# A change to a kernel

A Trainium2 kernel in raw Bass. Each change is traced through the code before it is run; then its result is given, and at the end why.

## The inputs

The reference program's inputs, by name, type and shape:

~~~text
x: float32 [6250, 256]
src: int32 [106250]
dst: int32 [106250]
L0_gnn_W_gcn: float32 [256, 64]
L0_gnn_b_gcn: float32 [64]
L0_gnn_W_out: float32 [64, 256]
L0_gnn_b_out: float32 [256]
L0_mix_w_qkv: float32 [256, 768]
L0_mix_b_qkv: float32 [768]
L0_mix_kln_g: float32 [32]
L0_mix_kln_b: float32 [32]
L0_mix_vln_g: float32 [32]
L0_mix_vln_b: float32 [32]
L0_mix_w1: float32 [256, 256]
L0_mix_b1: float32 [256]
L0_mix_w2: float32 [256, 256]
L0_mix_b2: float32 [256]
L0_ffn_Wr: float32 [256, 8]
L0_ffn_br: float32 [8]
L0_ffn_W1: float32 [8, 256, 256]
L0_ffn_b1: float32 [8, 256]
L0_ffn_g1: float32 [8, 256]
L0_ffn_be1: float32 [8, 256]
L0_ffn_m1: float32 [8, 256]
L0_ffn_v1: float32 [8, 256]
L0_ffn_W2: float32 [8, 256, 256]
L0_ffn_b2: float32 [8, 256]
L0_ffn_g2: float32 [8, 256]
L0_ffn_be2: float32 [8, 256]
L0_ffn_m2: float32 [8, 256]
L0_ffn_v2: float32 [8, 256]
L0_ffn_Wo: float32 [8, 256, 256]
L0_ffn_bo: float32 [8, 256]
L1_gnn_W: float32 [256, 256]
L1_gnn_att_src: float32 [8, 32]
L1_gnn_att_dst: float32 [8, 32]
L1_gnn_bias: float32 [256]
L1_mix_w_qkv: float32 [256, 1536]
L1_mix_w_out: float32 [512, 256]
L1_mix_b_out: float32 [256]
L1_ffn_W_gat: float32 [256, 16]
L1_ffn_att_src: float32 [4, 4]
L1_ffn_att_dst: float32 [4, 4]
L1_ffn_b_gat: float32 [16]
L1_ffn_ln_gamma: float32 [16]
L1_ffn_ln_beta: float32 [16]
L1_ffn_W1: float32 [4, 256, 512]
L1_ffn_b1: float32 [4, 512]
L1_ffn_W2: float32 [4, 512, 256]
L1_ffn_b2: float32 [4, 256]
L1_ffn_edge_index: int32 [2, 131072]
~~~

## The kernel

This version passes the check below. Parts that the changes do not touch are left out, as marked.

~~~python
import math
from contextlib import ExitStack
import concourse.bass as bass
from concourse import mybir
F32 = mybir.dt.float32
BF16 = mybir.dt.bfloat16
I32 = mybir.dt.int32
U32 = mybir.dt.uint32
ALU = mybir.AluOpType
ACT = mybir.ActivationFunctionType
AXX = mybir.AxisListType.X
ENG = mybir.EngineType
P = 128
N = 6250
D = 256
C = D // P
W = -(-N // P)
NP = W * P
TPI = 7
ITER = W // TPI
TOK = TPI * P
HALF = TOK // 2
assert W % TPI == 0 and HALF <= 512
HEADS = 8
HC0 = 32
HC1 = 64
# ... lines 27 to 30 left out
GH, GC = 8, 32
GROW = GH * GC + GH
E0, E1 = 8, 4
HID1 = 512
FH, FC = 4, 4
FROW = FH * FC + FH
LN_EPS = 1e-5
# ... lines 38 to 62 left out
    def sb(self, name, shape, dt=F32):
        return self.ctx.enter_context(self.nc.sbuf_tensor(f"{self.tag}_{name}", shape, dt, side=self.side))
    def ps(self, name, shape, dt=F32):
        return self.ctx.enter_context(self.nc.psum_tensor(f"{self.tag}_{name}", shape, dt))
    def sem(self, name):
        self.sems.append(self.nc.alloc_semaphore(f"{self.tag}_{name}"))
        return self.sems[-1]
class Steps:
    def __init__(self, eng, sem, start=0):
        self.eng, self.sem, self.n = eng, sem, start
    def then(self, ins):
        ins.then_inc(self.sem, 1)
        self.n += 1
        self.eng.wait_ge(self.sem, self.n)
def rows(ap):
    return ap.rearrange("(c p) n -> p c n", p=P)
def spread(ap, n=P):
# ... lines 80 to 104 left out
class Norm:
    def __init__(self, f, R, sets=1, small=False):
        self.R, self.sets = R, sets
        self.stats = f.sb("stats", [P, TPI, 6])
        self.mv = f.sb("mv", [P, TPI, 2])
        self.var = f.sb("var", [P, TPI])
        self.std = f.sb("std", [P, TPI])
        self.rstd = f.sb("rstd", [P, TPI])
        if not small:
            self.xn = f.sb("xn", [P, TPI, D])
            self.xt = f.sb("xt", [P, sets * TPI, C, P])
        self.pt = f.ps("pt", [P, 2, 512])
        self.s_stat, self.s_mv, self.s_var, self.s_std, self.s_rstd = (
            f.sem(n) for n in ("stat", "mv", "var", "std", "rstd"))
        self.s_seen = f.sem("seen")
        self.s_xn, self.s_tp, self.s_xt, self.s_xr = (f.sem(n) for n in ("xn", "tp", "xt", "xr"))
    def statistics(self, v, i):
        for j in range(TPI):
            self.tile_statistics(v, i, j)
        self.aggregate(v, i)
# ... lines 125 to 133 left out
    def normalise(self, v, i):
        R = self.R
        v.wait_ge(self.s_std, i + 1)
        v.reciprocal(self.rstd[:, :], self.std[:, :]).then_inc(self.s_rstd, 1)
        v.wait_ge(self.s_rstd, i + 1)
        v.wait_ge(self.s_tp, TPI * i)
        for j in range(TPI):
            v.tensor_scalar(self.xn[:, j], xtile(R, TPI * i + j), self.mv[:, j, 0:1], self.rstd[:, j:j + 1],
                            ALU.subtract, ALU.mult).then_inc(self.s_xn, 1)
# ... lines 143 to 147 left out
    def scalar_root(self, a, i):
        a.wait_ge(self.s_var, i + 1)
        a.activation(self.std[:, :], self.var[:, :], ACT.Sqrt).then_inc(self.s_std, 1)
# ... lines 151 to 185 left out
        self.diag = f.sb("diag", [P, P])
# ... lines 187 to 193 left out
class Prelude:
    ROWS = 6
# ... lines 196 to 201 left out
    PAIRS = HALFKV // P
# ... lines 203 to 210 left out
        self.nc, self.R, self.A = nc, R, A
        self.GROUPS = Stage1.first()
        self.wkv = self.weights(R)
# ... lines 214 to 230 left out
        self.std = f.sb("std", [P, 2, 2 * HEADS])
# ... lines 232 to 237 left out
            f.sem(n) for n in ("st", "made", "hot", "sum", "acc", "zero", "one"))
        self.s_ahead, self.s_mask, self.s_node = f.sem("ahead"), f.sem("mask"), f.sem("node")
        self.s_rows = [f.sem(f"rows{b}") for b in range(self.ROWS)]
        self.s_xt = [f.sem(f"xt{k}") for k in range(self.XTB)]
        self.s_c, self.s_kvp, self.s_kc, self.s_sq, self.s_red, self.s_var, self.s_std, self.s_k1, self.s_kv = (
            f.sem(n) for n in ("c", "kvp", "kc", "sq", "red", "var", "std", "k1", "kv"))
# ... lines 244 to 293 left out
        R = self.R
# ... lines 295 to 332 left out
        R = self.R
# ... lines 334 to 357 left out
    def vector(self, v):
        R = self.R
        st = Steps(v, self.s_st)
# ... lines 361 to 385 left out
        def weigh(n):
# ... lines 387 to 392 left out
            per = HEADS // self.PAIRS
# ... lines 394 to 434 left out
class Front:
# ... lines 436 to 440 left out
    J = -(-GSLOTS // P)
# ... lines 442 to 444 left out
        self.nc, self.R, self.A = nc, R, A
        J = self.J
        assert self.HALVES * self.BAT == GB and self.TILE_AT >= 1
        self.nm = Norm(f, R, self.SETS, small=True)
        self.wkv = Prelude.weights(R)
        at = C * Prelude.KV
        self.nm.xn = Prelude.store(R, at, TPI * D).rearrange("p (j d) -> p j d", j=TPI)
        at += TPI * D
        self.nm.xt = Prelude.store(R, at, self.SETS * TPI * C * P).rearrange("p (j c t) -> p j c t", j=self.SETS * TPI, c=C)
# ... lines 454 to 460 left out
        self.lo = f.sb("lo", [P, GB], BF16)
        self.hi = f.sb("hi", [P, GB], BF16)
# ... lines 463 to 470 left out
        self.std = f.sb("dstd", [P, W])
        self.wext = f.sb("wext", [P, C, GCN])
        self.gsum = f.sb("gsum", [P, C, 2 * HEADS])
# ... lines 474 to 487 left out
        self.one = f.sb("one", [P, W])
# ... lines 489 to 491 left out
        self.slot = f.sb("slot", [P, J])
        self.cmp = f.sb("cmp", [P, J, W - 1])
        self.mul = f.sb("mul", [P, J, W - 1])
        self.win = f.sb("win", [P, J])
# ... lines 496 to 498 left out
        self.win_i = f.sb("win_i", [P, J], I32)
# ... lines 500 to 506 left out
            f.sem(n) for n in ("st", "loaded", "cut", "signed", "cleared"))
# ... lines 508 to 510 left out
        self.s_w, self.s_kv, self.s_ep, self.s_ec, self.s_tab, self.s_xa = (
            f.sem(n) for n in ("w", "kv", "ep", "ec", "tab", "xa"))
        self.s_out = [f.sem(f"out{k}") for k in range(self.TABS)]
# ... lines 514 to 527 left out
    def sync(self, s):
        A, R, nm = self.A, self.R, self.nm
        s.dma_start(self.di[:, :], A.gdst_t).then_inc(self.s_loaded, 16)
        s.dma_start(self.si[:, :], A.gsrc_t).then_inc(self.s_loaded, 16)
        for i in range(ITER):
            lo, hi = TPI * i, min(TPI * (i + 1), W - 1)
# ... lines 534 to 546 left out
        with self.nc.allow_non_contiguous_dma(reason="one number per slot, once"):
# ... lines 548 to 564 left out
        R, nm = self.R, self.nm
# ... lines 566 to 572 left out
        R, nm = self.R, self.nm
# ... lines 574 to 619 left out
    def scalar(self, a):
        R, nm = self.R, self.nm
# ... lines 622 to 632 left out
        def normalise(i, j):
            if i >= ITER:
                return
            n = TPI * i + j
            a.wait_ge(nm.s_rstd, i + 1)
            if i:
                a.wait_ge(nm.s_tp, n - TPI + 1)
            a.activation(nm.xn[:, j], R.X[:, n, :], ACT.Identity, bias=R.less[:, n:n + 1],
                         scale=nm.rstd[:, j:j + 1]).then_inc(nm.s_xn, 1)
# ... lines 642 to 679 left out
    def vector(self, v):
        R, nm, J, last = self.R, self.nm, self.J, W - 1
        st = Steps(v, self.s_st)
# ... lines 683 to 694 left out
        def statistics(i):
            v.wait_ge(self.s_x[i], 32 if i == ITER - 1 else 16)
            nm.statistics(v, i)
# ... lines 698 to 720 left out
        def centred(c):
            G, hd = 2 * HEADS, HC0
            w3 = self.wkv[:, c, :].rearrange("p (g e) -> p g e", g=G)
# ... lines 724 to 763 left out
        def slots():
            blk, win, off, mul = self.blk[:, :], self.win[:, :], self.off[:, :], self.mul[:, :, :]
            for k, total in enumerate((blk, win)):
                st.then(v.tensor_tensor(mul, self.cmp[:, :, :], self.gaps[:, k, 1:W].unsqueeze(1).to_broadcast([P, J, last]),
                                        ALU.mult))
                st.then(v.tensor_reduce(total, mul, AXX, ALU.add))
            st.then(v.tensor_scalar(blk, blk, order[:, 0, 0:1], None, ALU.add))
            st.then(v.tensor_tensor(blk, blk, self.slot[:, :], ALU.add))
            st.then(v.tensor_scalar(win, win, order[:, 2, 0:1], None, ALU.add))
            st.then(v.tensor_scalar(self.blk_i[:, :], blk, float(GB - 1), None, ALU.min))
            st.then(v.tensor_copy(self.win_i[:, :], win))
            st.then(v.tensor_scalar(off, blk, float(GB), -float(1 << 22), ALU.is_ge, ALU.mult))
            st.then(v.scalar_tensor_tensor(off, win, float(P), off, ALU.mult, ALU.add))
            v.sem_inc(self.s_tabbed, 1)
        def split():
            for j in range(J):
                v.wait_ge(self.s_gath[j], 16)
                v.tensor_scalar(self.srcf[:, j], self.pair[:, j, :, 0], float(N - 1), None, ALU.min).then_inc(self.s_split, 1)
                v.tensor_scalar(self.dstf[:, j], self.pair[:, j, :, 1], self.off[:, j:j + 1], None, ALU.subtract)\
                    .then_inc(self.s_split, 1)
            v.wait_ge(self.s_split, 2 * J)
            v.tensor_copy(self.dstb[:, :, :], self.dstf[:, :, :]).then_inc(self.s_short, 1)
        def put(j):
            if j >= J:
                return
            v.wait_ge(self.s_turned, j + 1)
            v.tensor_copy(R.gsrc[:, j * P:(j + 1) * P], self.pt[:, j % 2, 0:P]).then_inc(self.s_put, 1)
            v.tensor_copy(R.gdst[:, j * P:(j + 1) * P], self.pt[:, j % 2, P:2 * P]).then_inc(self.s_put, 1)
# ... lines 792 to 859 left out
def block_mask(g, st, tile, width):
    st.then(g.memset(tile[:, :], 1.0))
    v = tile[:, :].rearrange("p (g e) -> p g e", e=width)
    n = P // width
    st.then(g.affine_select(out=v, in_=v, compare_op=ALU.is_ge, fill=0.0, base=0,
                            pattern=[[-width, n], [0, width]], channel_multiplier=1))
    st.then(g.affine_select(out=v, in_=v, compare_op=ALU.is_ge, fill=0.0, base=width - 1,
                            pattern=[[width, n], [0, width]], channel_multiplier=-1))
def fold0(nc, R, A):
    with Phase(nc, "fold0") as f:
        diag, wqt, w1, bq, b1 = R.ahead.diag, R.ahead.wqt, R.ahead.w1, R.ahead.bq, R.ahead.b1
# ... lines 871 to 912 left out
def xtile(R, n):
    return R.X[:, bass.ds(n, 1), :].rearrange("p a d -> p (a d)")
class RouterSort:
    LOG, FREE = 17, 10
    SUB = [(k, b) for k in range(1, LOG + 1) for b in range(k - 1, -1, -1)]
    FIRST = FREE * (FREE + 1) // 2
    PIECE = 8
    UNIT1 = 1 + -(-FIRST // PIECE)
    COUNT0 = UNIT1 + 3 * (LOG - FREE)
    COUNTS = 8
# ... lines 923 to 925 left out
        self.nc, self.R, self.A = nc, R, A
# ... lines 927 to 933 left out
        self.s_rec, self.s_part, self.s_step, self.s_piece, self.s_back, self.s_cnt, self.s_out = (
            f.sem(n) for n in ("srec", "spart", "sstep", "spiece", "sback", "scnt", "sout"))
    @classmethod
    def span(cls, u):
        if u < cls.UNIT1:
            lo = cls.PIECE * (u - 1)
            return max(lo, 0), max(min(lo + cls.PIECE, cls.FIRST), 0)
        k, part = divmod(u - cls.UNIT1, 3)
        lo = cls.FIRST + sum(cls.FREE + n for n in range(1, k + 1))
# ... lines 943 to 1022 left out
    def vector(self, v, st, u, part):
# ... lines 1024 to 1033 left out
        elif self.COUNT0 <= u < self.TOTAL:
            lo = 1 + self.COUNTS * (u - self.COUNT0)
# ... lines 1036 to 1042 left out
        if u < self.COUNT0 and part == 3:
            v.sem_inc(self.s_piece, 1)
# ... lines 1045 to 1047 left out
class Stage1:
    ROWS = 5
    HOTS = 3
    PAIRS = -(-TPI // 2)
# ... lines 1052 to 1063 left out
    def groups(cls, u):
        mark, at = cls.need(0), 0
        for n in range(1, ITER):
            end = E0 * (n - 1) + 6
            if u < end:
                lo = mark + (cls.need(n) - mark) * (u - at) // (end - at)
# ... lines 1070 to 1073 left out
    def share(cls, u, k):
        lo, hi = cls.groups(u)
# ... lines 1076 to 1081 left out
    def uses(self):
        def coming(n, what, count):
            return [(what, n, k) for k in range(count)]
        PAIRS = self.PAIRS
        out = coming(0, "mix", 4) + coming(0, "ht", 2) + coming(0, "y", PAIRS) + coming(0, "xt", PAIRS)
        out += coming(0, "lg", 1)
        for c in range(ITER):
            more = c + 1 < ITER
            for e in range(E0):
                su = self.sorting(c, e)
                turn = RouterSort.turns(su)
# ... lines 1093 to 1105 left out
    def __init__(self, f, nc, R, A):
        self.nc, self.R, self.A = nc, R, A
        self.GROUPS = self.need(ITER - 1)
        self.acc = R.gacc
        PAIRS = self.PAIRS
# ... lines 1111 to 1137 left out
        self.var = f.sb("var", [P, TPI])
        self.std = f.sb("std", [P, TPI])
        self.rstd = f.sb("rstd", [P, TPI])
        self.xn = f.sb("xn", [P, TPI, D])
# ... lines 1142 to 1146 left out
        self.h1 = f.sb("h1", [P, C, TOK])
        self.h2 = f.sb("h2", [P, C, TOK])
        self.pe = f.ps("pe", [P, 2, 512])
        self.ph = f.ps("ph", [P, 3, 512])
        self.po = f.ps("po", [P, 2, 2, D])
        self.side = f.ps("side", [P, 512])
        self.s_w = [f.sem(f"w{e}") for e in range(E0)]
        self.s_st, self.s_bn, self.s_bnr, self.s_scaled, self.s_made, self.s_cnt = (
            f.sem(n) for n in ("st", "bn", "bnr", "scaled", "made", "cnt"))
        self.s_rows = [f.sem(f"rows{b}") for b in range(self.ROWS)]
# ... lines 1157 to 1159 left out
        self.s_hf, self.s_nd, self.s_ndr, self.s_hr = (f.sem(n) for n in ("hf", "nd", "ndr", "hr"))
        self.s_bs, self.s_mv, self.s_var, self.s_std, self.s_xn = (f.sem(n) for n in ("bs", "mv", "var", "std", "xn"))
# ... lines 1162 to 1167 stand in the diff
        for what, n, k in self.uses():
            if what == "y":
# ... lines 1170 to 1179 left out
    FIRST = {("mix", 0): ("ph", 0, None), ("mix", 1): ("ph", 1, None), ("mix", 2): ("ph", 2, None),
             ("mix", 3): ("side", 0, None), ("ht", 0): ("pe", 0, None), ("ht", 1): ("pe", 1, None),
             ("y", 0): ("po", 0, None), ("y", 1): ("po", 1, None), ("y", 2): ("ph", 0, ("mix", 0)),
# ... lines 1183 to 1206 left out
        A, R = self.A, self.R
# ... lines 1208 to 1221 left out
    def pool(self, g):
        self.sort.pool(g)
        for q in range(self.GROUPS):
            b = q % self.ROWS
            if q >= self.ROWS:
                g.wait_ge(self.s_sum, q - self.ROWS + 1)
            for u in range(GROUP):
                t = GROUP * (self.first() + q) + u
                g.indirect_dma_start(self.rows[:, b, u, :], None, self.R.tab0,
                                     bass.IndirectOffsetOnAxis(self.R.gsrc[:, t:t + 1], 0)).then_inc(self.s_rows[b], 16)
    def tensor(self, t):
        R = self.R
# ... lines 1234 to 1242 left out
        def edges(q):
            b = q % self.ROWS
            t.wait_ge(self.s_hot, q + 1)
            t.wait_ge(self.s_rows[b], 16 * GROUP * (q // self.ROWS + 1))
# ... lines 1247 to 1253 left out
        def mix(n, q):
# ... lines 1255 to 1262 left out
            if q == 3:
                t.wait_ge(self.s_side, self.at["mix", n, 3] + 1)
                t.sem_inc(self.s_mixed, 1)
# ... lines 1266 to 1282 left out
        def turn_rows(n, k):
            take("xt", n, k)
            t.wait_ge(self.s_xn, TPI * n + self.pair(k)[-1] + 1)
# ... lines 1286 to 1406 left out
    def scalar(self, a):
# ... lines 1408 to 1457 left out
        a.activation(self.scale[:, :, :], self.scale[:, :, :], ACT.Sqrt).then_inc(self.s_bnr, 1)
# ... lines 1459 to 1501 left out
    def vector(self, v):
        R = self.R
        st = Steps(v, self.s_st)
        sst = Steps(v, self.sort.s_step)
        win = {}
        def x(n, j):
            return R.X[:, bass.ds(win[n][j], 1), :].rearrange("p a d -> p (a d)")
# ... lines 1509 to 1532 left out
        def gather_sums(n, done):
# ... lines 1534 to 1543 left out
            v.sem_inc(self.s_nd, 1)
        def finish_sums(n):
# ... lines 1546 to 1552 left out
            v.sem_inc(self.s_hr, 1)
        def take_rest(n):
            for k in range(self.PAIRS):
# ... lines 1556 to 1559 left out
                for j in self.pair(k):
                    v.wait_ge(self.s_x, 2 * TPI * n + j + 1)
                    v.bn_stats(self.stats[:, j], x(n, j)).then_inc(self.s_bs, 1)
        def aggregate(n):
            v.wait_ge(self.s_bs, TPI * (n + 1))
            for j in range(TPI):
                v.bn_aggr(self.mv[:, j], self.stats[:, j]).then_inc(self.s_mv, 1)
            v.wait_ge(self.s_mv, TPI * (n + 1))
            v.tensor_scalar(self.var[:, :], self.mv[:, :, 1], LN_EPS, None, ALU.add).then_inc(self.s_var, 1)
        def deviation(n):
            v.wait_ge(self.s_std, n + 1)
# ... lines 1571 to 1573 left out
        def normalise(n, k):
            for j in self.pair(k):
                v.tensor_scalar(self.xn[:, j], x(n, j), self.mv[:, j, 0:1], self.rstd[:, j:j + 1], ALU.subtract,
                                ALU.mult).then_inc(self.s_xn, 1)
        wide = self.mx[:, :].unsqueeze(2).to_broadcast([P, TPI, E0])
        def take_logits(n):
            arrived("lg", n, 0)
            v.tensor_tensor(self.lg[:, :, :], self.side[:, 0:TPI * E0].rearrange("p (j e) -> p j e", e=E0),
                            self.br[:, :].unsqueeze(1).to_broadcast([P, TPI, E0]), ALU.add).then_inc(self.s_lr, 1)
# ... lines 1583 to 1585 left out
            v.sem_inc(self.s_lg, 1)
        def weigh_gates(n):
# ... lines 1588 to 1603 left out
            v.sem_inc(self.s_gate, 1)
        def add_bias(n, k):
            arrived("bo", n, k)
            before = E0 * n + k + (k < 2)
            for j in self.pair(k):
                v.wait_ge(self.s_a, TPI * before + j + 1)
                v.tensor_tensor(x(n, j), x(n, j), self.side[:, (j - 2 * k) * D:(j - 2 * k + 1) * D], ALU.add)\
                    .then_inc(self.s_x, 1)
        def weighted(c, e, k):
            unit = E0 * c + e
# ... lines 1614 to 1619 left out
            for j in self.pair(k):
                if e >= 1:
# ... lines 1622 to 1627 stand in the diff
        st.then(v.tensor_scalar(scale[:, :, :], bn[:, :, 4, :], BN_EPS, None, ALU.add))
        v.sem_inc(self.s_bn, 1)
        gather_sums(0, 0)
        v.wait_ge(self.s_bnr, 1)
        st.then(v.reciprocal(scale[:, :, :], scale[:, :, :]))
        st.then(v.tensor_tensor(scale[:, :, :], scale[:, :, :], bn[:, :, 1, :], ALU.mult))
        st.then(v.tensor_tensor(shift[:, :, :], bn[:, :, 0, :], bn[:, :, 3, :], ALU.subtract))
        st.then(v.tensor_tensor(shift[:, :, :], shift[:, :, :], scale[:, :, :], ALU.mult))
        st.then(v.tensor_tensor(shift[:, :, :], shift[:, :, :], bn[:, :, 2, :], ALU.add))
        v.sem_inc(self.s_scaled, 1)
# ... lines 1638 to 1651 left out
        for k in range(self.PAIRS):
            normalise(0, k)
        take_logits(0)
        for c in range(ITER):
            more = c + 1 < ITER
            for e in range(E0):
                unit = E0 * c + e
# ... lines 1659 to 1663 left out
                    gather_sums(c + 1, self.share(unit, 0).stop)
                if e == 7 and more:
# ... lines 1666 to 1671 stand in the diff
                if e == 7 and more:
                    aggregate(c + 1)
# ... lines 1674 to 1680 left out
                for k in range(self.PAIRS):
# ... lines 1682 to 1685 left out
                    if e == 7 and more:
                        normalise(c + 1, k)
# ... lines 1688 to 1690 left out
                if su == self.sort.KEEP:
                    v.wait_ge(self.s_side, self.at["sum", 0, 0] + 1)
# ... lines 1693 to 1698 stand in the diff
        self.nc, self.R = nc, R
        J = self.J
        self.si = f.sb("qsi", [P, W], I32)
        self.bi = f.sb("qbi", [P, W], I32)
# ... lines 1703 to 1709 left out
        self.named = f.sb("qnamed", [1, 2, W], I32)
        self.one = f.sb("qone", [P, W])
        self.ends = f.sb("qends", [P, W])
        self.gaps = f.sb("qgaps", [P, 2, W])
        self.slot_i = f.sb("qslot_i", [P, J], I32)
        self.slot = f.sb("qslot", [P, J])
        at = C * Stage2.KV + 2 * J * P
        self.cmp, self.mul = (Stage2.store(R, at + k * J * (W - 1), J * (W - 1)).rearrange("p (j w) -> p j w", j=J)
                              for k in range(2))
        self.win = f.sb("qwin", [P, J])
# ... lines 1720 to 1726 stand in the diff
        at = C * Stage2.KV
        self.srcf, self.dstf = (Stage2.store(R, at + k * J * P, J * P).rearrange("p (j e) -> p j e", e=P) for k in range(2))
# ... lines 1729 to 1733 left out
        self.po = f.ps("qpo", [P, 512])
        (self.s_made, self.s_step, self.s_keyed, self.s_columns, self.s_moved, self.s_ordered, self.s_tabbed, self.s_cut,
         self.s_split, self.s_turned, self.s_put, self.s_out, self.s_short) = (f.sem(n) for n in (
# ... lines 1737 to 1739 left out
    def pool(self, g):
        g.iota(self.slot_i[:, :], pattern=[[P, self.J]], base=0, channel_multiplier=1).then_inc(self.s_made, 1)
        g.memset(self.one[:, :], 1.0).then_inc(self.s_made, 1)
        g.wait_ge(self.s_tabbed, 1)
        for j in range(self.J):
            g.indirect_dma_start(self.edge[:, j], None, self.R.fkeys,
                                 bass.IndirectOffsetOnAxis(self.blk_i[:, j:j + 1], 0)).then_inc(self.s_gath[j], 16)
    def keys(self, v, st):
        R, row, last = self.R, self.row, W - 1
# ... lines 1749 to 1759 left out
        v.sem_inc(self.s_keyed, 1)
    def ranks(self, v, st):
# ... lines 1762 to 1766 left out
        v.sem_inc(self.s_moved, 1)
    def places(self, v, st):
        order, last, J = self.order, W - 1, self.J
# ... lines 1770 to 1773 left out
        st.then(v.tensor_tensor_scan(self.ends[:, :], self.one[:, :], order[:, 1, :], 0.0, ALU.mult, ALU.add))
        st.then(v.tensor_tensor(order[:, 0, :], order[:, 0, :], self.ends[:, :], ALU.subtract))
        st.then(v.tensor_tensor(order[:, 0, :], order[:, 0, :], order[:, 1, :], ALU.add))
        st.then(v.tensor_tensor(self.gaps[:, 0, 1:W], order[:, 0, 1:W], order[:, 0, 0:last], ALU.subtract))
        st.then(v.tensor_tensor(self.gaps[:, 1, 1:W], order[:, 2, 1:W], order[:, 2, 0:last], ALU.subtract))
        st.then(v.tensor_tensor(self.cmp[:, :, :], self.ends[:, 0:last].unsqueeze(1).to_broadcast([P, J, last]),
                                self.slot[:, :].unsqueeze(2).to_broadcast([P, J, last]), ALU.is_le))
    def slots(self, v, st):
        order, last, J = self.order, W - 1, self.J
        blk, win, off, mul = self.blk[:, :], self.win[:, :], self.off[:, :], self.mul[:, :, :]
        for k, total in enumerate((blk, win)):
            st.then(v.tensor_tensor(mul, self.cmp[:, :, :], self.gaps[:, k, 1:W].unsqueeze(1).to_broadcast([P, J, last]),
                                    ALU.mult))
            st.then(v.tensor_reduce(total, mul, AXX, ALU.add))
# ... lines 1788 to 1798 stand in the diff
            if j >= 2:
                v.wait_ge(self.s_split, 2 * (j - 1))
            v.tensor_scalar(self.srci[:, j % 2], self.edge[:, j], SPAN - 1, None, ALU.bitwise_and).then_inc(self.s_cut, 1)
            v.tensor_scalar(self.dsti[:, j % 2], self.edge[:, j], SBITS, SPAN - 1, ALU.arith_shift_right,
                            ALU.bitwise_and).then_inc(self.s_cut, 1)
            v.wait_ge(self.s_cut, 2 * j + 2)
            v.tensor_scalar(self.srcf[:, j], self.srci[:, j % 2], float(N - 1), None, ALU.min).then_inc(self.s_split, 1)
            v.tensor_scalar(self.dstf[:, j], self.dsti[:, j % 2], self.off[:, j:j + 1], None, ALU.subtract)\
                .then_inc(self.s_split, 1)
# ... lines 1808 to 1815 stand in the diff
    def columns(self, t):
        t.wait_ge(self.s_keyed, 1)
        for k in range(3):
            t.transpose(self.pc[0:W, k * P:(k + 1) * P], self.row[:, k, :], self.R.ident[:, :])
        t.transpose(self.pc[0:W, 3 * P:4 * P], self.key[:, :], self.R.ident[:, :]).then_inc(self.s_columns, 1)
    def ordered(self, t):
        t.wait_ge(self.s_moved, 1)
        for k in range(3):
# ... lines 1824 to 1829 stand in the diff
            t.wait_ge(self.s_put, 2 * (j - 1))
# ... lines 1831 to 1846 stand in the diff
    KV = 2 * HEADS * HC1
    with Phase(nc, "tab1") as f:
        nm = Norm(f, R)
# ... lines 1850 to 1852 left out
        gsum = f.sb("gsum", [P, C, 2 * HEADS])
        gmax = f.sb("gmax", [P, GH])
        pext = f.ps("pext", [P, 2, 512])
# ... lines 1856 to 1861 stand in the diff
            @block.sync
            def _(s):
                s.dma_start(wext[:, :, 0:GH * GC], rows(A.gat_w)).then_inc(s_w, 16)
                for k, row in enumerate((A.gat_src, A.gat_dst)):
                    s.dma_start(att[:, k, :], spread(row)).then_inc(s_w, 16)
                s.dma_start(wkv, rows(A.m1_kv)).then_inc(s_kv, 16)
                for i in range(ITER):
                    for j in range(TPI):
                        n = TPI * i + j
# ... lines 1871 to 1883 stand in the diff
            def _(g):
                rt.pool(g)
                g.wait_ge(s_gm, 1)
                g.partition_all_reduce(R.gmaxa[:, :], gmax[:, :], P, bass.bass_isa.ReduceOp.max)
# ... lines 1888 to 1895 stand in the diff
                        st.then(v.tensor_tensor(wa[:, :], wext[:, c, 0:GH * GC], att[:, k, :], ALU.mult))
                        o = GH * GC + k * GH
                        st.then(v.tensor_reduce(wext[:, c, o:o + GH], wa[:, :].rearrange("p (h c) -> p h c", h=GH),
                                                AXX, ALU.add))
                v.sem_inc(s_ready, 1)
                qst = Steps(v, rt.s_step)
# ... lines 1902 to 1928 stand in the diff
            @block.scalar
            def _(a):
                def taken(i, j):
                    n = TPI * i + j
# ... lines 1933 to 1947 stand in the diff
            @block.tensor
            def _(t):
                nm.tensor(t, 0, 0)
                for i in range(ITER):
                    for j in range(TPI):
# ... lines 1953 to 1957 left out
                        if n >= 2:
                            t.wait_ge(s_ec, 2 * (n - 1))
# ... lines 1960 to 1965 left out
                        if (i, j) == (0, 3):
# ... lines 1967 to 1978 stand in the diff
    HOTT = 3
# ... lines 1980 to 1984 left out
    KV = 2 * HEADS * HC1
    HALFKV = KV // 2
    FEAT = GH * GC
    PAIRS = HALFKV // P
# ... lines 1989 to 1997 left out
    def __init__(self, f, nc, R, A):
        self.nc, self.R, self.A = nc, R, A
        self.wkv = self.weights(R)
# ... lines 2001 to 2015 left out
        self.diag = f.sb("diag", [P, P])
# ... lines 2017 to 2029 left out
        self.lm = self.sq[:, 0:W * GH].rearrange("p (w h) -> p w h", h=GH)
# ... lines 2031 to 2033 left out
        self.var = f.sb("var", [P, HEADS])
        self.std = f.sb("std", [P, HEADS])
        self.rs = f.sb("rs", [P, HEADS])
        self.po = f.ps("po", [P, self.BANKS, 512])
# ... lines 2038 to 2043 left out
        self.s_st, self.s_count, self.s_lm, self.s_d0, self.s_e0, self.s_a0, self.s_zero = (
            f.sem(n) for n in ("st", "count", "lm", "d0", "e0", "a0", "zero"))
        self.s_rows = [f.sem(f"rows{b}") for b in range(self.ROWS)]
# ... lines 2047 to 2051 left out
        self.s_fw, self.s_mask, self.s_kvs, self.s_bd, self.s_pm, self.s_m1, self.s_pw = (
            f.sem(n) for n in ("fw", "mask", "kvs", "bd", "pm", "m1", "pw"))
        self.s_weff, self.s_row, self.s_mix, self.s_mixed = (f.sem(n) for n in ("weff", "row", "mix", "mixed"))
        self.s_xt = [f.sem(f"xt{k}") for k in range(self.XTB)]
        self.s_kvp, self.s_kc, self.s_sq, self.s_var, self.s_std, self.s_k1, self.s_kv = (
            f.sem(n) for n in ("kvp", "kc", "sq", "var", "std", "k1", "kv"))
# ... lines 2058 to 2069 left out
    def sync(self, s):
        def dst_rows(q):
# ... lines 2072 to 2074 left out
            s.dma_start(self.bc[:, q % self.BCB], spread(row)).then_inc(self.s_bc[q % self.BCB], 16)
# ... lines 2076 to 2082 left out
        for q in range(self.GROUPS):
# ... lines 2084 to 2093 left out
            if q == self.FOLD:
                s.wait_ge(self.s_kvp, 2 * W)
# ... lines 2096 to 2104 stand in the diff
                t = GROUP * q + u
                g.indirect_dma_start(self.rows[:, b, u, :], None, self.R.tab1,
                                     bass.IndirectOffsetOnAxis(self.R.gsrc[:, t:t + 1], 0)).then_inc(self.s_rows[b], 16)
    def tensor(self, t):
        R = self.R
        def scores(q):
            if q >= self.GROUPS:
                return
            near = placed(t, [self.adl[:, bass.ds(w, 1), :, :].rearrange("p a k h -> p (a k h)")
                              for w in self.windows(ENG.PE, q)])
            t.wait_ge(self.s_tt, q + 1)
            if q == 0:
                t.wait_ge(self.s_lm, 1)
# ... lines 2118 to 2198 left out
    def scalar(self, a):
        R = self.R
# ... lines 2201 to 2218 left out
        def weight(q):
# ... lines 2220 to 2225 left out
            a.activation(self.rows[:, q % self.ROWS, :, self.FEAT:GROW], self.d[:, q % 2], ACT.Exp).then_inc(self.s_ex, 1)
        def keys_taken(n, half):
# ... lines 2228 to 2230 left out
            if half == 0 and n >= 2:
                a.wait_ge(self.s_var, n - 1)
# ... lines 2233 to 2241 left out
        def root(n):
            a.wait_ge(self.s_var, n + 1)
            a.activation(self.std[:, :], self.var[:, :], ACT.Sqrt).then_inc(self.s_std, 1)
# ... lines 2245 to 2249 left out
        a.activation(R.gat[:, :, self.FEAT:GROW], self.z0[:, :, :], ACT.Exp).then_inc(self.s_e0, 1)
# ... lines 2251 to 2262 left out
    def vector(self, v):
        R = self.R
        st = Steps(v, self.s_st)
# ... lines 2266 to 2299 left out
        def own_edges(q):
            lo, hi = GROUP * q, min(GROUP * q + GROUP, W)
# ... lines 2302 to 2362 left out
        adst, low, lm, z0 = R.adl[:, :, 0:GH], R.adl[:, :, GH:2 * GH], self.lm[:, :, :], self.z0[:, :, :]
# ... lines 2364 to 2397 left out
def router_table(nc, R, A):
    FX = FH * FC
    EXT = FX + 2 * FH
    with Phase(nc, "rtab") as f:
        nm = Norm(f, R, ITER, small=True)
        nm.xn = f.sb("xn", [P, TPI, D])
        nm.xt = R.gat[:, :, 0:D].rearrange("p w (c t) -> p w c t", c=C)
# ... lines 2405 to 2417 left out
        with nc.Block() as block:
# ... lines 2419 to 2514 left out
            def _(a):
                def normalise(i, j):
                    if i >= ITER:
                        return
                    n = TPI * i + j
                    a.wait_ge(nm.s_rstd, i + 1)
                    if i:
                        a.wait_ge(nm.s_tp, n - TPI + 1)
                    a.activation(nm.xn[:, j], R.X[:, n, :], ACT.Identity, bias=less[:, j:j + 1],
                                 scale=nm.rstd[:, j:j + 1]).then_inc(nm.s_xn, 1)
# ... lines 2525 to 2554 left out
class Stage3:
    ROWS = 10
# ... lines 2557 to 2566 left out
    LAST = 2
# ... lines 2568 to 2575 left out
        self.nc, self.R, self.A, self.out = nc, R, A, out
# ... lines 2577 to 2592 left out
        self.lm = f.sb("lm", [P, W, FH])
# ... lines 2594 to 2607 left out
        self.po = f.ps("po", [P, self.SUMB, 512])
        self.pad = f.ps("pad", [P, GROUP, PARTS, 2 * FH])
        self.px = f.ps("px", [P, 2, 512])
        self.py = f.ps("py", [P, 2, 512])
        self.s_st, self.s_count, self.s_lm, self.s_d0, self.s_e0, self.s_a0, self.s_bias = (
            f.sem(n) for n in ("st", "count", "lm", "d0", "e0", "a0", "bias"))
# ... lines 2614 to 2620 left out
        self.s_h, self.s_g, self.s_y, self.s_take, self.s_x, self.s_out = (
            f.sem(n) for n in ("h", "g", "y", "take", "x", "out"))
        self.s_var, self.s_std, self.s_sc, self.s_soft = (f.sem(n) for n in ("var", "std", "sc", "soft"))
        self.plan()
    def plan(self):
# ... lines 2626 to 2648 left out
        for g in range(Q):
            for what, pair, k in self.steps[g]:
# ... lines 2651 to 2655 left out
                if g < self.ready[self.judge(u)] + 2:
                    used = [self.place[x] for x in self.kept if self.ready[self.judge(x[0])] + 1 + self.SHARES >= g]
                    slot = next(x for x in range(W) if x not in used)
# ... lines 2659 to 2836 left out
    def vector(self, v):
# ... lines 2838 to 2979 left out
        v.sem_inc(self.s_col, 1)
        for q in range(4):
            one_hot(q)
        adst, low, lm, z0 = R.rdst[:, :, 0:FH], R.rdst[:, :, FH:2 * FH], self.lm[:, :, :], self.z0[:, :, :]
# ... lines 2984 to 2992 left out
        v.sem_inc(self.s_lm, 1)
        st.then(v.scalar_tensor_tensor(z0, z0, 0.2, z0, ALU.mult, ALU.max))
        v.tensor_tensor(z0, z0, lm, ALU.subtract).then_inc(self.s_d0, 1)
# ... lines 2996 to 3038 left out
    def sync(self, s):
        A, R = self.A, self.R
        def dst_rows(q):
# ... lines 3042 to 3046 left out
            s.dma_start(self.bc[:, q % self.BCB], spread(row)).then_inc(self.s_bc[q % self.BCB], 16)
# ... lines 3048 to 3054 left out
        def finished(u):
# ... lines 3056 to 3059 left out
            for j in range(full):
                s.dma_start(whole[:, bass.ds(ws[j], 1), :], R.X[:, bass.ds(ws[j], 1), :]).then_inc(self.s_out, 16)
            if full < n:
                s.dma_start(self.out[(W - 1) * P:N, :], R.X[0:N - (W - 1) * P, W - 1, :]).then_inc(self.s_out, 16)
# ... lines 3064 to 3071 left out
        s.wait_ge(self.s_out, 16 * W)
class Shared:
    pass
def build(nc, A, out):
    R = Shared()
    R.tab0 = nc.dram_tensor("tab0", [NP, GPAD], BF16).ap()
    R.tab1 = nc.dram_tensor("tab1", [NP, GROW], F32).ap()
# ... lines 3079 to 3082 left out
    R.wdram = nc.dram_tensor("wdram", [16 * P], I32).ap()
# ... lines 3084 to 3088 left out
    with Phase(nc, "all") as f, ExitStack() as late:
# ... lines 3090 to 3101 left out
        with Phase(nc, "graph") as g:
            R.gstart = g.sb("gstart", [P, W])
            R.nsrc = g.sb("nsrc", [P, W])
            R.gsrc = g.sb("gsrc", [P, GT], U32)
# ... lines 3106 to 3111 stand in the diff
                    R.kvsum = kv.sb("sum", [P, 512])
                    R.less = kv.sb("less", [P, W])
                    R.more = kv.sb("more", [P, W])
                    R.brow = kv.sb("brow", [PARTS, 2 * HEADS * HC0], BF16)
# ... lines 3116 to 3193 left out
~~~

## The check

Each version is built for the chip and then run in the instruction-level simulator with its race detector on. The run must end, and the outputs must be finite and agree with the reference within bounds. A version can fail by a data race, a semaphore race, a deadlock, NaN or inf, wrong values, a read of memory that it has not written, or a refusal by the build. The simulator fills memory that was never written with NaN and refuses most reads of bytes that still belong to an earlier tile.

## Change 1, to the kernel above

~~~diff
--- before.py
+++ after.py
@@ -1162,6 +1162,9 @@
         self.s_lr, self.s_lg, self.s_ex, self.s_gate, self.s_total = (
             f.sem(n) for n in ("lr", "lg", "ex", "gate", "total"))
         self.s_h, self.s_g, self.s_o, self.s_a = (f.sem(n) for n in ("h", "g", "o", "a"))
+        self.last_stats = f.sb("lstats", [P, TPI, 6])
+        self.last_mv = f.sb("lmv", [P, TPI, 2])
+        self.s_ls, self.s_lm, self.s_lk = (f.sem(n) for n in ("ls", "lm", "lk"))
         self.sort = RouterSort(f, nc, R, A)
         self.at = {u: k for k, u in enumerate(self.uses())}
         self.free, acts = [], 0
@@ -1622,6 +1625,19 @@
                     v.wait_ge(self.s_a, TPI * (unit - 1) + j + 1)
                 v.scalar_tensor_tensor(x(c, j), self.po[:, q % 2, j - 2 * k, :], self.gate[:, c % 2, j, e:e + 1], x(c, j),
                                        ALU.mult, ALU.add).then_inc(self.s_a, 1)
+        def final_statistics(n):
+            v.wait_ge(self.s_a, TPI * E0 * (n + 1))
+            for j in range(TPI):
+                v.bn_stats(self.last_stats[:, j], x(n, j)).then_inc(self.s_ls, 1)
+            v.wait_ge(self.s_ls, TPI * (n + 1))
+            if n:
+                v.wait_ge(self.s_lk, TPI * n)
+            for j in range(TPI):
+                v.bn_aggr(self.last_mv[:, j], self.last_stats[:, j]).then_inc(self.s_lm, 1)
+            v.wait_ge(self.s_lm, TPI * (n + 1))
+            for j in range(TPI):
+                v.tensor_copy(R.spread[:, bass.ds(win[n][j], 1), :].rearrange("p a d -> p (a d)"), self.last_mv[:, j])\
+                    .then_inc(self.s_lk, 1)
         st.then(v.tensor_tensor(self.wout[GCN:GCOL, :], self.wout[GCN:GCOL, :], self.b2[GCN:GCOL, :], ALU.add))
         v.sem_inc(self.s_made, 1)
         scale, shift, bn = self.scale, self.shift, self.bn
@@ -1666,6 +1682,8 @@
                     take_rest(c + 1)
                 if su is not None:
                     self.sort.vector(v, sst, su, 0)
+                if e == 6 and c:
+                    final_statistics(c - 1)
                 add_edges(self.share(unit, 1))
                 if e == 6 and more:
                     finish_sums(c + 1)
@@ -1693,6 +1711,7 @@
                     v.tensor_copy(R.fstart[:, :], self.side[:, 0:W]).then_inc(self.s_total, 1)
                 if e == 7 and more:
                     take_logits(c + 1)
+        final_statistics(ITER - 1)
 class RouterTables:
     J = -(-(-(-(FSLOTS + TURN) // P) * P) // P)
     def __init__(self, f, nc, R):
@@ -1720,7 +1739,8 @@
         self.blk = f.sb("qblk", [P, J])
         self.off = f.sb("qoff", [P, J])
         self.blk_i = f.sb("qblk_i", [P, J], U32)
-        self.win_i = f.sb("qwin_i", [P, J], I32)
+        self.win_i = f.sb("qwin_i", [J, P], I32)
+        self.s_wins, self.s_wint, self.s_wini = (f.sem(n) for n in ("qwins", "qwint", "qwini"))
         self.edge = f.sb("qedge", [P, J, P], I32)
         self.srci = f.sb("qsrci", [P, 2, P], I32)
         self.dsti = f.sb("qdsti", [P, 2, P], I32)
@@ -1788,11 +1808,14 @@
         st.then(v.tensor_scalar(blk, blk, order[:, 0, 0:1], None, ALU.add))
         st.then(v.tensor_tensor(blk, blk, self.slot[:, :], ALU.add))
         st.then(v.tensor_scalar(win, win, order[:, 2, 0:1], None, ALU.add))
+        v.sem_inc(self.s_wins, 1)
         st.then(v.tensor_scalar(self.blk_i[:, :], blk, float(FB - 1), None, ALU.min))
-        st.then(v.tensor_copy(self.win_i[:, :], win))
         st.then(v.tensor_scalar(off, blk, float(FB), -float(1 << 22), ALU.is_ge, ALU.mult))
         st.then(v.scalar_tensor_tensor(off, win, float(P), off, ALU.mult, ALU.add))
         v.sem_inc(self.s_tabbed, 1)
+    def named_windows(self, v):
+        v.wait_ge(self.s_wint, 1)
+        v.tensor_copy(self.win_i[:, :], self.po[0:self.J, 2 * P:3 * P]).then_inc(self.s_wini, 1)
     def split(self, v, js):
         for j in js:
             v.wait_ge(self.s_gath[j], 16)
@@ -1808,8 +1831,8 @@
         if js[-1] == self.J - 1:
             v.wait_ge(self.s_split, 2 * self.J)
             v.tensor_copy(self.dstb[:, :, :], self.dstf[:, :, :]).then_inc(self.s_short, 1)
-    def put(self, v):
-        for j in range(self.J):
+    def put(self, v, js):
+        for j in js:
             v.wait_ge(self.s_turned, j + 1)
             v.tensor_copy(self.src_ix[:, j * P:(j + 1) * P], self.pt[:, j % 2, 0:P]).then_inc(self.s_put, 1)
             v.tensor_copy(self.dst_rel[:, j * P:(j + 1) * P], self.pt[:, j % 2, P:2 * P]).then_inc(self.s_put, 1)
@@ -1824,6 +1847,9 @@
             t.matmul(self.po[:, k * W:(k + 1) * W], self.col[0:W, k, :], self.move[0:W, :], start=True, stop=True)
         t.matmul(self.po[0:1, 3 * W:4 * W], self.rank[0:W, 0:1], self.R.ident[0:W, 0:W], start=True, stop=True)\
             .then_inc(self.s_ordered, 1)
+    def turn_windows(self, t):
+        t.wait_ge(self.s_wins, 1)
+        t.transpose(self.po[0:self.J, 2 * P:3 * P], self.win[:, :], self.R.ident[:, :]).then_inc(self.s_wint, 1)
     def turn(self, t, j):
         t.wait_ge(self.s_split, 2 * (j + 1))
         if j >= 2:
@@ -1831,16 +1857,17 @@
         t.transpose(self.pt[:, j % 2, 0:P], self.srcf[:, j], self.R.ident[:, :])
         t.transpose(self.pt[:, j % 2, P:2 * P], self.dstf[:, j], self.R.ident[:, :]).then_inc(self.s_turned, 1)
     def sync_slots(self, s):
-        s.wait_ge(self.s_tabbed, 1)
-        with self.nc.allow_non_contiguous_dma(reason="one number per slot, once"):
-            s.dma_start(self.R.wdram[0:self.J * P].rearrange("(j p) -> p j", p=P), self.win_i[:, :]).then_inc(self.s_out, 16)
+        s.wait_ge(self.s_wini, 1)
+        s.dma_start(self.R.wdram[0:self.J * P].rearrange("(j p) -> j p", p=P), self.win_i[:, :]).then_inc(self.s_out, 16)
         s.dma_start(self.R.named, self.named[0:1, :, :].rearrange("a k w -> a (k w)")).then_inc(self.s_out, 16)
-    def sync_edges(self, s):
+    def sync_rows(self, s):
         s.wait_ge(self.s_short, 1)
         s.dma_start(self.R.drowr.rearrange("(j p) e -> p j e", p=P), self.dstb[:, :, :]).then_inc(self.s_out, 16)
+    def sync_edges(self, s):
         s.wait_ge(self.s_put, 2 * self.J)
         s.dma_start(self.R.rsrcd, self.src_ix[:, :]).then_inc(self.s_out, 16)
         s.dma_start(self.R.rdreld, self.dst_rel[:, :]).then_inc(self.s_out, 16)
+    def sync_done(self, s):
         s.wait_ge(self.s_out, 16 * 5)
 def table1(nc, R, A):
     EXT = GROW + GH
@@ -1856,6 +1883,9 @@
         s_w, s_kv, s_st, s_ready, s_ep, s_ec, s_out, s_gm = (
             f.sem(n) for n in ("w", "kv", "st", "ready", "ep", "ec", "out", "gm"))
         s_xd = [f.sem(f"xd{j}") for j in range(TPI)]
+        var = f.sb("wvar", [P, W])
+        std = rstd = var
+        LAST = TPI - 3
         wkv = Stage2.weights(R)
         rt = RouterTables(f, nc, R)
         with nc.Block() as block:
@@ -1871,13 +1901,19 @@
                         s.wait_ge(nm.s_xt, n + 1)
                         s.dma_start(R.xtd[n:n + 1, :, :].rearrange("a p d -> p (a d)"),
                                     nm.xt[:, j].rearrange("p c t -> p (c t)")).then_inc(s_xd[j], 16)
-                    s.wait_ge(s_ec, 2 * TPI * (i + 1))
-                    s.dma_start(R.tab1[i * TOK:(i + 1) * TOK, :].rearrange("(t p) d -> p t d", p=P),
-                                R.gat[:, TPI * i:TPI * (i + 1), :]).then_inc(s_out, 16)
-                    if i == 4:
+                        if (i, j) == (ITER - 1, TPI - 2):
+                            rt.sync_edges(s)
+                    for lo, hi in ((0, TPI),) if i + 1 < ITER else ((0, LAST), (LAST, TPI)):
+                        lo, hi = TPI * i + lo, TPI * i + hi
+                        s.wait_ge(s_ec, 2 * hi)
+                        s.dma_start(R.tab1[lo * P:hi * P, :].rearrange("(t p) d -> p t d", p=P), R.gat[:, lo:hi, :])\
+                            .then_inc(s_out, 16)
+                    if i == 3:
                         rt.sync_slots(s)
-                rt.sync_edges(s)
-                s.wait_ge(s_out, 16 * ITER)
+                    if i == 5:
+                        rt.sync_rows(s)
+                rt.sync_done(s)
+                s.wait_ge(s_out, 16 * (ITER + 1))
                 for j in range(TPI):
                     s.wait_ge(s_xd[j], 16 * ITER)
             @block.gpsimd
@@ -1888,8 +1924,17 @@
             @block.vector
             def _(v):
                 st = Steps(v, s_st)
-                nm.statistics(v, 0)
-                nm.normalise(v, 0)
+                def normalise(i):
+                    for j in range(TPI):
+                        n = TPI * i + j
+                        if i:
+                            v.wait_ge(nm.s_tp, n - TPI + 1)
+                        v.tensor_scalar(nm.xn[:, j], xtile(R, n), R.spread[:, n, 0:1], rstd[:, n:n + 1], ALU.subtract,
+                                        ALU.mult).then_inc(nm.s_xn, 1)
+                v.tensor_scalar(var[:, :], R.spread[:, :, 1], LN_EPS, None, ALU.add).then_inc(nm.s_var, 1)
+                v.wait_ge(nm.s_std, 1)
+                st.then(v.reciprocal(rstd[:, :], std[:, :]))
+                normalise(0)
                 v.wait_ge(s_w, 48)
                 for c in range(C):
                     for k in range(2):
@@ -1902,27 +1947,29 @@
                 rt.keys(v, qst)
                 for i in range(ITER):
                     if i + 1 < ITER:
-                        nm.statistics(v, i + 1)
-                        nm.normalise(v, i + 1)
+                        normalise(i + 1)
                     if i == 0:
                         rt.ranks(v, qst)
                     if i == 1:
                         rt.places(v, qst)
+                        rt.slots(v, qst)
                     if i == 2:
-                        rt.slots(v, qst)
+                        rt.named_windows(v)
+                    if i == 3:
+                        rt.split(v, range(0, 5))
                     if i == 4:
-                        rt.split(v, range(0, 5))
+                        rt.split(v, range(5, rt.J))
                     if i == 5:
-                        rt.split(v, range(5, rt.J))
-                    if i == 1:
+                        rt.put(v, range(TPI))
+                    if i == 2:
                         v.wait_ge(s_kv, 16)
-                    if 1 <= i < 1 + C:
-                        w3 = wkv[:, i - 1, :].rearrange("p (g e) -> p g e", g=2 * HEADS)
-                        st.then(v.tensor_reduce(gsum[:, i - 1, :], w3, AXX, ALU.add))
-                        st.then(v.tensor_scalar(gsum[:, i - 1, :], gsum[:, i - 1, :], 1.0 / HC1, None, ALU.mult))
-                        st.then(v.tensor_tensor(w3, w3, gsum[:, i - 1, :].unsqueeze(2).to_broadcast([P, 2 * HEADS, HC1]),
+                    if 2 <= i < 2 + C:
+                        w3 = wkv[:, i - 2, :].rearrange("p (g e) -> p g e", g=2 * HEADS)
+                        st.then(v.tensor_reduce(gsum[:, i - 2, :], w3, AXX, ALU.add))
+                        st.then(v.tensor_scalar(gsum[:, i - 2, :], gsum[:, i - 2, :], 1.0 / HC1, None, ALU.mult))
+                        st.then(v.tensor_tensor(w3, w3, gsum[:, i - 2, :].unsqueeze(2).to_broadcast([P, 2 * HEADS, HC1]),
                                                 ALU.subtract))
-                rt.put(v)
+                rt.put(v, range(TPI, rt.J))
                 v.wait_ge(s_ec, 2 * W)
                 v.tensor_reduce(gmax[:, :], R.gat[:, :, GH * GC:GROW].rearrange("p t h -> p h t"), AXX, ALU.max)\
                     .then_inc(s_gm, 1)
@@ -1933,15 +1980,14 @@
                     a.wait_ge(s_ep, n + 1)
                     a.activation(R.gat[:, n, :], pext[:, n % 2, 0:GROW], ACT.Copy).then_inc(s_ec, 1)
                     a.activation(R.adl[:, n, 0:GH], pext[:, n % 2, GROW:EXT], ACT.Copy).then_inc(s_ec, 1)
-                nm.scalar_root(a, 0)
+                a.wait_ge(nm.s_var, 1)
+                a.activation(std[:, :], var[:, :], ACT.Sqrt).then_inc(nm.s_std, 1)
                 for i in range(ITER):
                     for j in range(TPI):
                         if i:
                             a.wait_ge(s_ep, TPI * (i - 1) + j + 1)
                             a.wait_ge(s_xd[j], 16 * i)
                         nm.scalar_copy(a, i, j)
-                        if j == TPI // 2 and i + 1 < ITER:
-                            nm.scalar_root(a, i + 1)
                         if j:
                             taken(i, j - 1)
                     taken(i, TPI - 1)
@@ -1967,12 +2013,12 @@
                             rt.columns(t)
                         if (i, j) == (1, 3):
                             rt.ordered(t)
-                        if (i, j) == (5, 5):
-                            rt.turn(t, 0)
-                            rt.turn(t, 1)
-                        if i == 6:
-                            rt.turn(t, j + 2)
-                assert rt.J == TPI + 2
+                        if (i, j) == (2, 5):
+                            rt.turn_windows(t)
+                        if i == 5:
+                            rt.turn(t, j)
+                        if i == 6 and TPI + j < rt.J:
+                            rt.turn(t, TPI + j)
 class Stage2:
     ROWS = 8
     HOTB = 4
@@ -2096,9 +2142,10 @@
                 s.dma_start(self.wqt, rows(self.A.m1_wqt)).then_inc(self.s_fw, 16)
                 s.dma_start(self.wout, rows(self.A.m1_wout)).then_inc(self.s_fw, 16)
     def pool(self, g):
-        block_mask(g, Steps(g, self.s_mask), self.diag, HC1)
         for q in range(self.GROUPS):
             b = q % self.ROWS
+            if q == self.ROWS:
+                block_mask(g, Steps(g, self.s_mask), self.diag, HC1)
             if q >= self.ROWS:
                 g.wait_ge(self.s_sum, GROUP * (q - self.ROWS + 1))
             for u in range(GROUP):
@@ -3106,6 +3153,7 @@
             R.gdst = g.sb("gdst", [P, GT], BF16)
             R.gwin = g.sb("gwin", [1, GT], I32)
             R.gperm = g.sb("gperm", [1, W], I32)
+            R.spread = g.sb("spread", [P, W, 2])
             with Phase(nc, "gcn") as h, ExitStack() as ahead:
                 R.gacc = h.sb("acc", [P, W, GCOL])
                 with Phase(nc, "kv") as kv:
~~~

### Trace

1. The hunks in order.
   - Stage1 init adds `last_stats`, `last_mv`, `s_ls`, `s_lm`, `s_lk`.
   - Stage1 vector adds `final_statistics`, called at `e == 6 and c` and after the loop. It writes `R.spread` through `win[n][j]`.
   - RouterTables: `win_i` becomes [J, P], with `s_wins`, `s_wint`, `s_wini`, `named_windows` and `turn_windows` on `po[0:J, 256:384]`. `put` takes a list, and the sync parts are divided.
   - table1: `var` [P, W] with `std = rstd = var`. `normalise(i)` reads `R.spread`. The table store is split at `LAST = 4` in the last trip.
   - The vector work moves one trip earlier. `rt.turn` moves to trips 5 and 6.
   - Stage2 pool delays `block_mask` to q == ROWS.
   - `R.spread` [P, 49, 2] is allocated.

2. Constants: W = ceil(6250/128) = 49, TPI = 7, ITER = 7, TOK = 896. The removed assertion gives J = TPI + 2 = 9.

3. `final_statistics(0)`: `v.wait_ge(self.s_a, 56)` covers TPI * E0 * 1 additions. Seven `bn_stats` bring `s_ls` to 7, which is waited, and seven `bn_aggr` bring `s_lm` to 7, which is waited before the copies. For n = 1 the stats are overwritten only after the earlier `s_lm` wait, and `last_mv` is rewritten only after `s_lk >= 7`. For n = 6 the waits are 392, 49, 42 and 49. All seven groups write `R.spread`, one tile per `win` entry, so 49 columns are covered if the windows are a permutation; those lines are left out. Same-engine read-after-write dependencies have waits here, as the Trainium skill's VectorE page asks.

4. Is `std = rstd = var` a race? Vector writes `var` and increments `nm.s_var`. Scalar waits for 1 and takes the root in place, giving `nm.s_std` 1. Vector waits for 1, then `st.then(v.reciprocal(...))` waits for its own completion. The readers in `normalise` follow that. This closes.

5. Is `po` at columns 256:384 safe? `ordered` writes columns 0 to 195. `turn_windows` waits for `s_wins`, raised after the `st.then` chains of `slots`, so the vector engine has worked through `places` by then. 9 rows by 128 columns of fp32 occupy 512 bytes in the same 2 KiB bank. `named_windows` reads after `s_wint`. The transpose starts at partition 0 and its destination columns are disjoint from the older ones. No conflict appears in the printed lines. The `wdram` store has 9 rows of 128 contiguous numbers and the same (j, p) order as before.

6. Does `turn_windows` at (2, 5) block? It needs `s_wins`, which vector raises in trip 1 after `places`. That needs `ordered`, issued at (1, 3), which needs `s_moved` from vector trip 0. Vector trip 2 first runs `normalise(3)`, whose last wait is n = 27, `s_tp >= 21`. Tile 20 is transposed around (2, 5) by a tensor engine that is not held by a later vector step. This progresses.

7. Split timing: vector trip 3 does `split` 0 to 4 and trip 4 does 5 to 8. The index `blk_i` is ready at `s_tabbed` from trip 1, so pool can gather. `split` waits on nothing from `turn`. `s_split` therefore reaches 10 and then 18 before vector trip 5. The conditions `s_split >= 2, 4, 6` for the first turns are met.

8. Can `turn` in trip 5 meet its other wait? In `turn`, for j >= 2, the line is `t.wait_ge(self.s_put, 2 * (j - 1))`. At (5, 0) and (5, 1) it is skipped. At (5, 2) it is `s_put >= 2`. The only increments of `s_put` are in `put`, two per j. Vector runs `rt.put(v, range(TPI))` in trip 5, but after `normalise(i + 1)`, which is `normalise(6)`.

9. `normalise(6)`: n = 42 to 48, each preceded by `v.wait_ge(nm.s_tp, n - TPI + 1)`, so 36, 37, 38, 39, 40, 41, 42. How far is `s_tp` when the tensor engine stands at (5, 2)? The tensor stream starts with `nm.tensor(t, 0, 0)` before the loops, one tile, and then goes on tile by tile, which gives a lookahead of one tile. The call inside the loop is in left-out lines. At (5, 2) at most tile (5, 3) = 38 has been transposed, so `s_tp` is 39. The count is one per tile: the old `v.wait_ge(nm.s_tp, TPI * i)` guarded reuse of all seven `xn` slots with exactly that number.

10. Vector thus passes n = 42 to 45 and stops at n = 46, which needs 40. It has not reached `put`, so `s_put` is 0. Tensor stops at `turn(t, 2)`, which needs `s_put >= 2`, and tile 39 is transposed only after it in tensor program order. The vector queue is strict FIFO, and the PE may only pull weight loads ahead; matmuls stay in program order, as the Trainium skill's TensorE page says. So neither side gets past.

11. Could another engine free it? Scalar's `scalar_copy` and `taken` raise `s_xt` and `s_ec`, never `s_tp` or `s_put`. Pool waits on `s_tabbed` and gathers only. Before the change, turns 0 and 1 at (5, 5) needed no `s_put`, and turns 2 to 8 ran in trip 6. Vector had no `normalise` left there and went on to `rt.put(v)`. The move one trip earlier puts `normalise(6)` in front of `put`.

12. Remaining places, briefly. Sync at (6, 5) waits for `s_put >= 18`. The table store is two DMAs in the last trip, 8 in all, matching `16 * (ITER + 1)`. `rt.s_out` still counts 5. In `block_mask`, Stage2 pool issues it later under the same `s_mask`; its consumers wait by count, in lines left out. None of these comes before the block at (5, 2).

13. Weighing: the circular wait does not depend on timing. Tensor at (5, 2) needs a `put` that vector issues only after tile 39 and later have been transposed by tensor itself. The one left-out dependency is the lookahead of `nm.tensor`, which the single call before the loop fixes at one tile. The forecast is a hang in table1, ahead of any output comparison.

Verdict before the run: it deadlocks (chance of passing: 4 in 100).

### Result

The version deadlocked.

~~~text
DeadlockException: Deadlock detected!
simulate(): machine quiescent with 23 timeline(s) still parked — deadlock:
  core 0 I-29599: parked on SemWait { wait: SyncWait { sync_type: semaphore, id: 108, ant_name: Some("tab1_xt"), wait_mode: sem_ge_imm, wait_value: Some(40), wait_reg: None }, receive_overhead_ns: 0 }
  core 0 I-29671: parked on SemWait { wait: SyncWait { sync_type: semaphore, id: 117, ant_name: Some("tab1_gm"), wait_mode: sem_ge_imm, wait_value: Some(1), wait_reg: None }, receive_overhead_ns: 35 }
  core 0 I-29931: parked on SemWait { wait: SyncWait { sync_type: semaphore, id: 107, ant_name: Some("tab1_tp"), wait_mode: sem_ge_imm, wait_value: Some(40), wait_reg: None }, receive_overhead_ns: 7 }
[cut]
~~~

## Trying a fix

Steps 8 to 10 found it. I-29931's `tab1_tp` wait for 40 is `normalise(6)` at n = 46. I-29599 wants `tab1_xt` 40, for tile 39. The tensor wait on `s_put` falls in the cut. Five puts must precede `normalise(6)`; all seven would likely block tile 42's transpose.

~~~diff
--- before.py
+++ after.py
@@ -1947,4 +1947,6 @@
                 rt.keys(v, qst)
                 for i in range(ITER):
+                    if i == 5:
+                        rt.put(v, range(TPI - 2))
                     if i + 1 < ITER:
                         normalise(i + 1)
@@ -1961,5 +1963,5 @@
                         rt.split(v, range(5, rt.J))
                     if i == 5:
-                        rt.put(v, range(TPI))
+                        rt.put(v, range(TPI - 2, TPI))
                     if i == 2:
                         v.wait_ge(s_kv, 16)
~~~

Puts 0 to 4 need turns through (5, 4), whose tiles come from `normalise(5)`. They raise `s_put` to 10, which is what `turn(6)` needs, so tensor can supply the `s_tp` of 42 for `normalise(6)`. Puts 5 and 6 then give 14 for `turn(8)`; the total stays 18. No memory is added. The remaining risk is a later fault in Stage2 or in left-out lines that the hang hid. Chance of passing: 85 in 100.

The patched version passed the check.

The run confirms that the reordered puts end the hang and that the check passes; the version was not run on a chip. The patch cures the fault. "Five puts must precede `normalise(6)`" is false: puts 0 to 2 are enough, put 0 before n = 46, 1 before 47, 2 before 48. Running all five first also holds `normalise(6)` behind turns 3 and 4, which the cycle does not require. That three are enough and that seven would block both rest on the lookahead in left-out lines, and neither was tried.

## Why change 1 failed

The rule comes from the code: each engine runs its waits in program order, so a consumer's wait must not stand in front of work that the producer needs to reach its increment. The Trainium skill's TensorE page keeps matmuls in program order. The cycle depends on no timing, so a chip would hang too (not run).

In the kernel before the change, turns 2 to 8 ran in trip 6, where vector has no `normalise` left before `put`.

The trace in hindsight. The forecast was right, and steps 8 to 10 decided it. Step 1 is false in "The vector work moves one trip earlier": `slots` and the two `split` calls do, `put` moves in part from after the loop into trip 5, and the `w3` centring moves one trip later, from trips 1 and 2 to trips 2 and 3. Step 5 is false in that `s_wins` is raised after the `st.then` chains of `slots`: three `st.then` calls, for `blk_i` and `off`, follow it. `win` is complete by then, so the step's conclusion holds. Step 11 is false in "Pool waits on `s_tabbed` and gathers only": after `rt.pool(g)` pool also has `g.wait_ge(s_gm, 1)` and `partition_all_reduce`, and the message's park on `tab1_gm` at 1 is that wait; it raises neither `s_tp` nor `s_put`, so the forecast stands. Step 11 is also false in "The move one trip earlier puts `normalise(6)` in front of `put`": vector ran `normalise(6)` before `put` in the old kernel too. What is new is that turns 2 to 4, which wait for `s_put`, stand on tensor in front of the transposes of tiles 39 to 41, for which `normalise(6)` waits. Steps 9 and 13 rested on left-out lines for the one-tile lookahead; the result bears it out if I-29931 is vector's wait, for then vector passed 39 and stopped at 40. The message names no engine, but `normalise(6)` at n = 46 is the only wait for that count in the printed lines. The window permutation in step 3 and the `s_mask` consumers in step 12 also rest on left-out lines; the patched version keeps those lines, so the check raised nothing there.

To carry over. When a change moves a producer's calls earlier on one engine, list what the consumer engine must finish before its matching calls, and check that none of it waits for work that the producer can reach only once those matching calls have run.
